# A change to a kernel

A Trainium2 kernel in raw Bass. Each change is traced through the code before it is run; then its result is given, and at the end why.

## The inputs

From the reference program:

~~~python
kernel_name = 'mk_adj_preln_d1_adj_r2_a31870'
_drawn_inputs = setup_inputs
def setup_inputs(seed: int=0):
    np.random.seed(seed)
    _w = jnp.asarray
    def _rec_inputs():
        import jax
        import jax.numpy as jnp
        _gk = jax.random.key(seed)
        x = -0.001547 + 1.001 * jax.random.normal(jax.random.fold_in(_gk, 1), (1354, 64), jnp.float32)
        _w = (1.0 + jnp.arange(1354, dtype=jnp.float32)) ** (-0.5)
        _w = _w / _w.mean()
        _pij = jnp.clip(0.0118168 * _w[:, None] * _w[None, :], 0.0, 1.0)
        _a = jax.random.uniform(jax.random.fold_in(_gk, 2), (1354, 1354)) < _pij
        _a = jnp.logical_or(_a, jnp.eye(1354, dtype=bool))
        _af = _a.astype(jnp.float32)
        _af = _af * jax.random.uniform(jax.random.fold_in(_gk, 3), (1354, 1354), jnp.float32, 0.05, 1)
        adj = _af
        return (x, adj)
    x, adj = _rec_inputs()
    def _L0_gnn_setup():
        import jax, jax.numpy as jnp
        import numpy as np
        def _laplacian(A):
            d = jnp.sum(A, axis=-1)
            dinv = 1.0 / jnp.sqrt(d)
            return A * dinv[:, None] * dinv[None, :]
        def _poly(A, theta):
            t = jax.nn.sigmoid(theta)
            N = A.shape[-1]
            P = jnp.eye(N, dtype=A.dtype)
            seg = P
            for i in range(theta.shape[0]):
                seg = seg @ A
                P = P + seg * t[i]
            return P
        key = jax.random.key(seed)
        k1, k2, k3, k4 = jax.random.split(key, 4)
        N, DIN, DOUT, K_CHEB = (2048, 64, 64, 2)
        return {'x': jax.random.normal(k1, (N, DIN), dtype=jnp.float32), 'A': jax.random.uniform(k2, (N, N), dtype=jnp.float32), 'theta': jax.random.normal(k3, (K_CHEB,), dtype=jnp.float32), 'W': jax.random.normal(k4, (DOUT, DIN), dtype=jnp.float32) / np.float32(np.sqrt(DIN)), 'b': jnp.zeros((DOUT,), dtype=jnp.float32), 'k': 4}
    _L0_gnn_all = _L0_gnn_setup()
    _L0_gnn_in = {k: v for k, v in _L0_gnn_all.items() if k in ('theta', 'W', 'b')}
    del _L0_gnn_all
    return {'x': x, 'adj': adj, 'L0_gnn_theta': _L0_gnn_in['theta'], 'L0_gnn_W': _L0_gnn_in['W'], 'L0_gnn_b': _L0_gnn_in['b']}
def setup_inputs(seed=0):
    import zlib
    import numpy as np
    out = dict(_drawn_inputs(seed))
    spreads = {'L0_gnn_b': (0.0, 0.1)}
    factors = {'L0_gnn_theta': 64.0}
    for name, (base, spread) in spreads.items():
        noise = np.random.default_rng([zlib.crc32(name.encode()), seed]).standard_normal(out[name].shape)
        drawn = base * np.exp(spread * noise) if base else spread * noise
        out[name] = jnp.asarray(drawn.astype(out[name].dtype))
    for name, factor in factors.items():
        out[name] = (out[name] * factor).astype(out[name].dtype)
    return out
~~~

## The kernel

This version passes the check below.

~~~python
from contextlib import ExitStack
import concourse.bass as bass
from concourse import mybir
def poly_graph_kernel(nc, x, adj, theta, W, b, out):
    f32, f32r, bf16, u32 = mybir.dt.float32, mybir.dt.float32r, mybir.dt.bfloat16, mybir.dt.uint32
    ALU, ACT, AX = mybir.AluOpType, mybir.ActivationFunctionType, mybir.AxisListType
    P = 128
    N, F = x.shape
    FULL = N // P
    NT = FULL + 1
    LAST = N - FULL * P
    NP = NT * P
    KEEP = 4
    EPS = 1e-5
    CH = [(c, min(c + 512, N)) for c in range(0, N, 512)]
    BLK = [range(c, min(c + 4, NT)) for c in range(0, NT, 4)]
    NC = len(BLK)
    RING = 3
    XR = 3
    HEAD = 2
    def rows(k):
        return P if k < FULL else LAST
    ctx = ExitStack()
    with ctx:
        def sb(name, shape, dt=f32):
            return ctx.enter_context(nc.sbuf_tensor(name, shape, dt))
        def sem(name):
            return ctx.enter_context(nc.semaphore(name))
        A_hi = sb("A_hi", [P, NT, N], f32r)
        A_lo = sb("A_lo", [P, NT, N], f32r)
        L_hi = sb("L_hi", [P, 2, NP], f32r)
        L_lo = sb("L_lo", [P, 2, NP], f32r)
        LT = sb("LT", [P, NP])
        row_stage = sb("row_stage", [P, 2, N])
        stream = sb("stream", [P, RING, N])
        prod = sb("prod", [P, XR, N])
        V = sb("V", [P, NP])
        vec_bc = sb("vec_bc", [P, N])
        y_out = sb("y_out", [P, NT, F])
        h = sb("h", [P, NT, F])
        ident = sb("ident", [P, P])
        t0_ident = sb("t0_ident", [P, P])
        gathered = sb("gathered", [P, KEEP, F])
        W_sb = sb("W_sb", [F, F])
        WT_sb = sb("WT_sb", [F, F])
        b_bc = sb("b_bc", [P, F])
        th = sb("th", [P, 2])
        t = sb("t", [P, 2])
        vec32 = sb("vec32", [P, 32])
        vec32T = sb("vec32T", [P, 32])
        deg = sb("deg", [P, NT])
        rdeg = sb("rdeg", [P, NT])
        s = sb("s", [P, NT])
        D = sb("D", [P, NT])
        yv = sb("yv", [P, NT])
        zv = sb("zv", [P, NT])
        deg2 = sb("deg2", [P, NT])
        w = sb("w", [P, NT])
        diag = sb("diag", [P, NT])
        c_col = sb("c_col", [P, NT])
        tmp = sb("tmp", [P, NT])
        mean = sb("mean", [P, NT])
        rstd = sb("rstd", [P, NT])
        top = sb("top", [P, 8])
        top2 = sb("top2", [P, 16])
        weight = sb("weight", [P, KEEP])
        index = sb("index", [P, 8], u32)
        xc = V[:, 0:NT * F].rearrange("p (k f) -> p k f", f=F)
        prod_flat = prod[:, :, :].rearrange("p a n -> p (a n)")
        hT = prod[0:F, 2, :]
        act_junk = prod[:, 2, :]
        head_LT = LT[:, 0:8 * P].rearrange("p (a m q) -> p a m q", m=2, q=P)
        U = [ctx.enter_context(nc.psum_tensor(f"U{i}", [P, 3 * 512], f32)) for i in range(2)]
        T = ctx.enter_context(nc.psum_tensor("T", [P, 2, 512], f32))
        hT_ps = U[1][0:F, 0:N]
        WT_ps = U[1][0:F, 3 * 512 - F:3 * 512]
        g_ps = U[1][:, 0:NT * F].rearrange("p (k f) -> p k f", f=F)
        g_dram = nc.dram_tensor("g_scratch", [N, F], f32).ap()
        vec_dram = nc.dram_tensor("vec_scratch", [NP], f32).ap()
        vec_cells = vec_dram.rearrange("(k b q) -> b k q", b=4, q=32)
        stage_in = [sem(f"stage_in{i}") for i in range(2)]
        stream_in = [sem(f"stream_in{i}") for i in range(RING + 2)]
        x_in, theta_in, small_in = sem("x_in"), sem("theta_in"), sem("small_in")
        x_padded = sem("x_padded")
        ident_zero, ident_ready = sem("ident_zero"), sem("ident_ready")
        cleared = sem("cleared")
        th_exp, t_part, t_ready, t0i_ready = sem("th_exp"), sem("t_part"), sem("t_ready"), sem("t0i_ready")
        ln_sum, ln_mean, ln_step, ln_centered = sem("ln_sum"), sem("ln_mean"), sem("ln_step"), sem("ln_centered")
        ln_var, ln_sqrt_in, ln_sqrt, ln_newton, ln_rstd, h_ready = (
            sem("ln_var"), sem("ln_sqrt_in"), sem("ln_sqrt"), sem("ln_newton"), sem("ln_rstd"), sem("h_ready"))
        hT_made, hT_copied, g_made, g_copied, g_stored = (
            sem("hT_made"), sem("hT_copied"), sem("g_made"), sem("g_copied"), sem("g_stored"))
        xb_ready = sem("xb_ready")
        deg_ready, rdeg_ready, s_ready = sem("deg_ready"), sem("rdeg_ready"), sem("s_ready")
        hi_ready, lo_ready = sem("hi_ready"), sem("lo_ready")
        T_made, T_used = sem("T_made"), sem("T_used")
        hd_scaled, hd_diag, hd_Lhi, hd_Llo = sem("hd_scaled"), sem("hd_diag"), sem("hd_Lhi"), sem("hd_Llo")
        LT_scaled, LT_ready, Lhi_ready, Llo_ready = (
            sem("LT_scaled"), sem("LT_ready"), sem("Lhi_ready"), sem("Llo_ready"))
        U_done, U_copied, tail_chunk = sem("U_done"), sem("U_copied"), sem("tail_chunk")
        rs_in, rs_sqrt, rs_step = sem("rs_in"), sem("rs_sqrt"), sem("rs_step")
        vec_col, vec_turned, vec_stored, vec_in = sem("vec_col"), sem("vec_turned"), sem("vec_stored"), sem("vec_in")
        mv_done = sem("mv_done")
        V_scaled, V_ready, top_ready, index_ready, weight_ready = (
            sem("V_scaled"), sem("V_ready"), sem("top_ready"), sem("index_ready"), sem("weight_ready"))
        gather_begun, term_added = sem("gather_begun"), sem("term_added")
        gather_in = [sem(f"gather_in{j}") for j in range(KEEP)]
        out_stored = sem("out_stored")
        def T_count(m, c):
            return 3 * m + c - 1
        streamed = list(range(HEAD, NT)) + list(range(NT)) * 2
        MV1 = NT - HEAD
        MV2 = MV1 + NT
        slots = [stream[:, i, :] for i in range(RING)] + [prod[:, i, :] for i in range(2)]
        slot_of = [n % len(slots) if n < MV1 else (n - MV1) % RING for n in range(len(streamed))]
        def occupant_before(n):
            return max((i for i in range(n) if slot_of[i] == slot_of[n]), default=None)
        def wait_streamed(engine, n):
            engine.wait_ge(stream_in[slot_of[n]], 16 * slot_of[:n + 1].count(slot_of[n]))
        block = ctx.enter_context(nc.Block())
        @block.sync
        def _(sp):
            def load_stage(m):
                sp.dma_start(row_stage[0:rows(m), m % 2, :],
                             adj[m * P:m * P + rows(m), :]).then_inc(stage_in[m % 2], 16)
            def load_stream(n):
                k = streamed[n]
                old = occupant_before(n)
                if old is not None and old < MV1:
                    sp.wait_ge(lo_ready, streamed[old] + 1)
                elif old is not None:
                    sp.wait_ge(mv_done, old - MV1 + 1)
                sp.dma_start(slots[slot_of[n]][0:rows(k), :],
                             adj[k * P:k * P + rows(k), :]).then_inc(stream_in[slot_of[n]], 16)
            def store_vector(v):
                sp.wait_ge(vec_turned, v + 1)
                for q in range(4):
                    sp.dma_start(vec_cells[q], vec32T[32 * q:32 * q + NT, :]).then_inc(vec_stored, 16)
            def broadcast_vector(v):
                sp.wait_ge(vec_stored, 64 * (v + 1))
                sp.dma_start(vec_bc[:, :], vec_dram[0:N].partition_broadcast(P)).then_inc(vec_in, 16)
            load_stage(0)
            load_stage(1)
            for n in range(MV1 + 1):
                load_stream(n)
            sp.wait_ge(lo_ready, HEAD)
            sp.wait_ge(T_made, NC + 1)
            load_stage(2)
            load_stage(3)
            store_vector(0)
            load_stream(MV1 + 1)
            broadcast_vector(0)
            for n in range(MV1 + 2, MV2 + 1):
                load_stream(n)
                if n == MV1 + 5:
                    sp.wait_ge(T_made, T_count(2, NC - 1))
                    load_stage(4)
                if n == MV1 + 8:
                    sp.wait_ge(T_made, T_count(3, NC - 1))
                    load_stage(5)
            store_vector(1)
            load_stream(MV2 + 1)
            broadcast_vector(1)
            for n in range(MV2 + 2, len(streamed)):
                load_stream(n)
            store_vector(2)
            broadcast_vector(2)
            with sp.Fori(3, FULL // 2) as pair:
                for i in range(2):
                    sp.wait_ge(T_made, 6 * pair + (3 * i - 5))
                    sp.dma_start(row_stage[:, i, :],
                                 adj[bass.ds((2 * pair + i) * P, P), :]).then_inc(stage_in[i], 16)
            sp.wait_ge(T_made, T_count(FULL - 2, NC - 1))
            load_stage(FULL)
            sp.wait_ge(term_added, KEEP * FULL)
            sp.dma_start(out[0:FULL * P, :].rearrange("(k p) f -> p k f", p=P),
                         y_out[:, 0:FULL, :]).then_inc(out_stored, 16)
            sp.wait_ge(term_added, KEEP * NT)
            sp.dma_start(out[FULL * P:N, :], y_out[0:LAST, FULL, :]).then_inc(out_stored, 16)
            sp.wait_ge(out_stored, 32)
        @block.gpsimd
        def _(pool):
            nc.gpsimd.memset(y_out[:, FULL, :], 0.0).then_inc(x_padded, 1)
            nc.gpsimd.memset(ident[:, :], 0.0).then_inc(ident_zero, 1)
            pool.wait_ge(ident_zero, 1)
            nc.gpsimd.affine_select(out=ident[:, :], in_=ident[:, :], compare_op=ALU.not_equal, fill=1.0,
                                    base=0, pattern=[[-1, P]], channel_multiplier=1).then_inc(ident_ready, 1)
            pool.wait_ge(x_in, 32)
            mean_bc = mean[:, :].unsqueeze(2).to_broadcast([P, NT, F])
            rstd_bc = rstd[:, :].unsqueeze(2).to_broadcast([P, NT, F])
            pool.wait_ge(ln_mean, 1)
            nc.gpsimd.tensor_tensor(xc, y_out[:, :, :], mean_bc, ALU.subtract).then_inc(ln_step, 1)
            pool.wait_ge(ln_step, 1)
            nc.gpsimd.tensor_tensor(h[:, :, :], xc, xc, ALU.mult).then_inc(ln_centered, 1)
            nc.gpsimd.tensor_scalar(xc, xc, 0.0, None, ALU.max).then_inc(ln_step, 1)
            pool.wait_ge(small_in, 32)
            nc.gpsimd.tensor_tensor(y_out[:, :, :], y_out[:, :, :],
                                    b_bc[:, :].unsqueeze(1).to_broadcast([P, NT, F]), ALU.add).then_inc(xb_ready, 1)
            pool.wait_ge(ln_step, 2)
            pool.wait_ge(ln_rstd, 1)
            nc.gpsimd.tensor_tensor(h[:, :, :], xc, rstd_bc, ALU.mult).then_inc(h_ready, 1)
            pool.wait_ge(g_copied, 1)
            pool.dma_start(g_dram[0:FULL * P, :].rearrange("(k p) f -> p k f", p=P),
                           h[:, 0:FULL, :]).then_inc(g_stored, 16)
            pool.dma_start(g_dram[FULL * P:N, :], h[0:LAST, FULL, :]).then_inc(g_stored, 16)
            pool.wait_ge(g_stored, 32)
            with pool.Fori(0, FULL) as r:
                pool.wait_ge(index_ready, r + 1)
                pool.sem_inc(gather_begun, 1)
                for j in range(KEEP):
                    nc.gpsimd.indirect_dma_start(
                        gathered[:, j, :], None, g_dram[:, :],
                        bass.IndirectOffsetOnAxis(ap=index[:, j:j + 1], axis=0)).then_inc(gather_in[j], 16)
            pool.wait_ge(index_ready, NT)
            for j in range(KEEP):
                nc.gpsimd.indirect_dma_start(
                    gathered[0:LAST, j, :], None, g_dram[:, :],
                    bass.IndirectOffsetOnAxis(ap=index[0:LAST, j:j + 1], axis=0)).then_inc(gather_in[j], 16)
        @block.scalar
        def _(act):
            act.dma_start(th[:, :], theta.partition_broadcast(P)).then_inc(theta_in, 16)
            act.wait_ge(theta_in, 16)
            nc.scalar.activation(t[:, :], th[:, :], ACT.Exp, scale=-1.0).then_inc(th_exp, 1)
            def row_sum(k):
                if k < HEAD:
                    act.wait_ge(stage_in[k], 16)
                    src = row_stage[:, k, :]
                else:
                    wait_streamed(act, k - HEAD)
                    src = slots[slot_of[k - HEAD]][0:rows(k), :]
                if k:
                    act.wait_ge(deg_ready, k)
                nc.scalar.activation(act_junk[0:rows(k), :], src, ACT.Copy,
                                     accum_out=deg[0:rows(k), k:k + 1]).then_inc(deg_ready, 1)
            def head_scale(k, m0, m1, count):
                kr = rows(k)
                nc.scalar.activation(head_LT[0:kr, k % 4, m0:m1, :], T[0:kr, m0:m1, (k % 4) * P:(k % 4 + 1) * P],
                                     ACT.Copy, scale=s[0:kr, k:k + 1]).then_inc(hd_scaled, 1)
                act.wait_ge(hd_scaled, count)
            def head_high(k, m0, m1):
                kr = rows(k)
                nc.scalar.activation(L_hi[0:kr, m0:m1, k * P:(k + 1) * P], head_LT[0:kr, k % 4, m0:m1, :],
                                     ACT.Copy).then_inc(hd_Lhi, 1)
            act.wait_ge(cleared, 1)
            row_sum(0)
            act.wait_ge(T_made, 1)
            act.wait_ge(s_ready, 1)
            head_scale(0, 0, 1, 1)
            act.wait_ge(hd_diag, 1)
            head_high(0, 0, 1)
            act.wait_ge(T_made, 2)
            head_scale(0, 1, 2, 2)
            head_high(0, 1, 2)
            row_sum(1)
            act.wait_ge(x_padded, 1)
            act.dma_start(y_out[:, 0:FULL, :], x[0:FULL * P, :].rearrange("(k p) f -> p k f", p=P)).then_inc(x_in, 16)
            act.dma_start(y_out[0:LAST, FULL, :], x[FULL * P:N, :]).then_inc(x_in, 16)
            act.dma_start(b_bc[:, :], b.partition_broadcast(P)).then_inc(small_in, 16)
            act.dma_start(W_sb[:, :], W).then_inc(small_in, 16)
            for k in range(1, NT):
                if k % 4 == 0:
                    act.wait_ge(T_made, k // 4 + 2)
                for i in {1: (2, 3), 2: (4, 5)}.get(k, (k + 3,)):
                    if i < NT:
                        row_sum(i)
                act.wait_ge(s_ready, k + 1)
                if k >= 4:
                    act.wait_ge(hd_Llo, k - 2)
                head_scale(k, 0, 2, k + 2)
                if k < HEAD:
                    act.wait_ge(hd_diag, k + 1)
                if k % 4 == 3 or k == NT - 1:
                    act.sem_inc(T_used, 1)
                head_high(k, 0, 2)
                if k == 6:
                    act.wait_ge(ln_sqrt_in, 1)
                    nc.scalar.activation(rstd[:, :], mean[:, :], ACT.Sqrt).then_inc(ln_sqrt, 1)
                if k == NT - 3:
                    act.wait_ge(deg_ready, NT)
                    nc.scalar.activation(D[:, :], deg[:, :], ACT.Sqrt).then_inc(rs_sqrt, 1)
            def scale_bank(c, bank):
                for k in BLK[c]:
                    ins = nc.scalar.activation(LT[0:rows(k), k * P:(k + 1) * P],
                                               T[0:rows(k), bank, (k % 4) * P:(k % 4 + 1) * P],
                                               ACT.Copy, scale=s[0:rows(k), k:k + 1])
                return ins
            def scale_tile(m, bank0):
                act.wait_ge(Llo_ready, m - 3 + NC)
                for c in range(NC):
                    act.wait_ge(T_made, 3 * m + (c - 1))
                    scale_bank(c, (bank0 + c) % 2).then_inc(T_used, 1)
            def high_tile(m, p):
                act.wait_ge(LT_ready, m - 1)
                act.wait_ge(U_done, m - 1)
                nc.scalar.activation(L_hi[:, p, :], LT[:, :], ACT.Copy).then_inc(Lhi_ready, 1)
            def copy_product(m, p, slot):
                act.wait_ge(U_done, m + 1)
                nc.scalar.activation(prod_flat[:, bass.ds(slot * N, N)],
                                     U[p][:, 0:N], ACT.Copy).then_inc(U_copied, 1)
            for c in range(NC):
                act.wait_ge(hd_Llo, (10, 12, 12)[c])
                act.wait_ge(T_made, T_count(2, c))
                scale_bank(c, c % 2).then_inc(T_used, 1)
                act.wait_ge(T_used, NC + c + 1)
                if c == 0:
                    act.wait_ge(LT_ready, 1)
                if c == NC - 1:
                    act.wait_ge(U_done, 1)
                cols = slice(BLK[c][0] * P, (BLK[c][-1] + 1) * P)
                nc.scalar.activation(L_hi[:, 0, cols], LT[:, cols], ACT.Copy).then_inc(Lhi_ready, 1)
                if c == 0:
                    copy_product(0, 0, 0)
            copy_product(1, 1, 1)
            scale_tile(3, 1)
            act.wait_ge(hT_made, 1)
            nc.scalar.activation(hT, hT_ps, ACT.Copy).then_inc(hT_copied, 1)
            nc.scalar.activation(WT_sb[:, :], WT_ps, ACT.Copy).then_inc(hT_copied, 1)
            high_tile(3, 1)
            act.wait_ge(g_made, 1)
            nc.scalar.activation(h[:, :, :], g_ps, ACT.Copy).then_inc(g_copied, 1)
            scale_tile(4, 0)
            high_tile(4, 0)
            copy_product(2, 0, 2)
            scale_tile(5, 1)
            act.wait_ge(rs_in, 1)
            nc.scalar.activation(w[:, :], deg2[:, :], ACT.Sqrt).then_inc(rs_sqrt, 1)
            def step(m, i):
                high_tile(m + (i + 1), (i + 1) % 2)
                act.wait_ge(V_scaled, m + (i - 3))
                copy_product(m + (i - 1), (i + 1) % 2, (m + (i - 1)) % XR)
            with act.Fori(2, FULL // 2 - 1) as pair:
                for i in range(2):
                    step(2 * pair, i)
                    scale_tile(2 * pair + (i + 2), i % 2)
            step(FULL - 2, 0)
            scale_tile(FULL, 0)
            step(FULL - 2, 1)
            act.wait_ge(V_scaled, FULL - 3)
            copy_product(FULL - 1, 1, (FULL - 1) % XR)
        @block.vector
        def _(dve):
            v = nc.vector
            def rsqrt_newton(dst, src, step_sem, base):
                v.reciprocal(dst, dst).then_inc(step_sem, 1)
                dve.wait_ge(step_sem, base + 1)
                v.tensor_tensor(tmp[:, :], dst, dst, ALU.mult).then_inc(step_sem, 1)
                dve.wait_ge(step_sem, base + 2)
                v.tensor_tensor(tmp[:, :], tmp[:, :], src, ALU.mult).then_inc(step_sem, 1)
                dve.wait_ge(step_sem, base + 3)
                v.tensor_scalar(tmp[:, :], tmp[:, :], -0.5, 1.5, ALU.mult, ALU.add).then_inc(step_sem, 1)
                dve.wait_ge(step_sem, base + 4)
                v.tensor_tensor(dst, dst, tmp[:, :], ALU.mult).then_inc(step_sem, 1)
                dve.wait_ge(step_sem, base + 5)
            v.memset(vec32[:, :], 0.0)
            v.memset(yv[:, :], 0.0)
            v.memset(zv[:, :], 0.0)
            v.memset(LT[:, FULL * P:NP], 0.0)
            v.memset(deg[:, :], 1.0).then_inc(cleared, 1)
            dve.wait_ge(th_exp, 1)
            v.tensor_scalar_add(t[:, :], t[:, :], 1.0).then_inc(t_part, 1)
            dve.wait_ge(t_part, 1)
            v.reciprocal(t[:, :], t[:, :]).then_inc(t_ready, 1)
            dve.wait_ge(t_ready, 1)
            dve.wait_ge(ident_ready, 1)
            v.tensor_scalar(t0_ident[:, :], ident[:, :], t[:, 0:1], None, ALU.mult).then_inc(t0i_ready, 1)
            def source(k):
                return row_stage[:, k, :] if k < HEAD else slots[slot_of[k - HEAD]][0:rows(k), :]
            def high(k):
                if k < HEAD:
                    dve.wait_ge(stage_in[k], 16)
                else:
                    wait_streamed(dve, k - HEAD)
                v.tensor_copy(A_hi[0:rows(k), k, :], source(k)).then_inc(hi_ready, 1)
            def low(k):
                dve.wait_ge(hi_ready, k + 1)
                v.tensor_tensor(A_lo[0:rows(k), k, :], source(k), A_hi[0:rows(k), k, :].bitcast(f32),
                                ALU.subtract).then_inc(lo_ready, 1)
            def scale_of(k):
                dve.wait_ge(deg_ready, k + 1)
                v.reciprocal(rdeg[:, k:k + 1], deg[:, k:k + 1]).then_inc(rdeg_ready, 1)
                dve.wait_ge(rdeg_ready, k + 1)
                v.tensor_scalar(s[:, k:k + 1], rdeg[:, k:k + 1], t[:, 1:2], None, ALU.mult).then_inc(s_ready, 1)
            def head_diagonal(k, count):
                dve.wait_ge(hd_scaled, count)
                v.tensor_tensor(head_LT[:, k, k, :], head_LT[:, k, k, :], t0_ident[:, :], ALU.add).then_inc(hd_diag, 1)
            def head_low(k, m0, m1, count):
                dve.wait_ge(hd_Lhi, count)
                kr = rows(k)
                v.tensor_tensor(L_lo[0:kr, m0:m1, k * P:(k + 1) * P], head_LT[0:kr, k % 4, m0:m1, :],
                                L_hi[0:kr, m0:m1, k * P:(k + 1) * P].bitcast(f32), ALU.subtract).then_inc(hd_Llo, 1)
            def turn_vector(n, col):
                v.tensor_copy(vec32[:, 0:NT], col).then_inc(vec_col, 1)
                dve.wait_ge(vec_col, n + 1)
                if n >= 1:
                    dve.wait_ge(vec_stored, 64 * n)
                v.transpose(vec32T[:, :], vec32[:, :]).then_inc(vec_turned, 1)
            dve.wait_ge(t0i_ready, 1)
            high(0)
            scale_of(0)
            head_diagonal(0, 1)
            low(0)
            head_low(0, 0, 1, 1)
            high(1)
            head_low(0, 1, 2, 2)
            scale_of(1)
            low(1)
            head_diagonal(1, 3)
            for k in range(1, NT):
                if k + 1 < NT:
                    high(k + 1)
                    scale_of(k + 1)
                head_low(k, 0, 2, k + 2)
                if k + 1 < NT:
                    low(k + 1)
                if k == 4:
                    dve.wait_ge(x_in, 32)
                    v.reduce_sum(mean[:, :], y_out[:, :, :], AX.X).then_inc(ln_sum, 1)
                    dve.wait_ge(ln_sum, 1)
                    v.tensor_scalar(mean[:, :], mean[:, :], 1.0 / F, None, ALU.mult).then_inc(ln_mean, 1)
                if k == 6:
                    dve.wait_ge(ln_centered, 1)
                    v.reduce_sum(mean[:, :], h[:, :, :], AX.X).then_inc(ln_var, 1)
                    dve.wait_ge(ln_var, 1)
                    v.tensor_scalar(mean[:, :], mean[:, :], 1.0 / F, EPS, ALU.mult, ALU.add).then_inc(ln_sqrt_in, 1)
                if k == 7:
                    dve.wait_ge(ln_sqrt_in, 1)
                    dve.wait_ge(ln_sqrt, 1)
                    rsqrt_newton(rstd[:, :], mean[:, :], ln_newton, 0)
                    dve.sem_inc(ln_rstd, 1)
                if k == NT - 3:
                    dve.wait_ge(rs_sqrt, 1)
                    rsqrt_newton(D[:, :], deg[:, :], rs_step, 0)
                    turn_vector(0, D[:, :])
            def add_diagonal(m):
                dve.wait_ge(T_used, 3 * m)
                v.tensor_tensor(LT[:, bass.ds(m * P, P)], LT[:, bass.ds(m * P, P)], t0_ident[:, :],
                                ALU.add).then_inc(LT_ready, 1)
            def low_L(m, p):
                dve.wait_ge(Lhi_ready, m - 2 + NC)
                v.tensor_tensor(L_lo_flat[:, bass.ds(p * NP, NP)], LT[:, :],
                                L_hi_flat[:, bass.ds(p * NP, NP)].bitcast(f32),
                                ALU.subtract).then_inc(Llo_ready, 1)
            def low_L2(c):
                cols = slice(BLK[c][0] * P, (BLK[c][-1] + 1) * P)
                dve.wait_ge(Lhi_ready, c + 1)
                v.tensor_tensor(L_lo[:, 0, cols], LT[:, cols], L_hi[:, 0, cols].bitcast(f32),
                                ALU.subtract).then_inc(Llo_ready, 1)
            L_lo_flat = L_lo[:, :, :].rearrange("p a n -> p (a n)")
            L_hi_flat = L_hi[:, :, :].rearrange("p a n -> p (a n)")
            def times_vector(n, dst, k0, k1):
                dve.wait_ge(vec_in, 16 * (n + 1))
                for k in range(k0, k1):
                    i = (MV1, MV2)[n] + k
                    wait_streamed(dve, i)
                    if NT * n + k:
                        dve.wait_ge(mv_done, NT * n + k)
                    v.tensor_tensor_reduce(out=V[0:rows(k), 0:N], in0=slots[slot_of[i]][0:rows(k), :],
                                           in1=vec_bc[0:rows(k), :], scale=1.0, scalar=0.0,
                                           op0=ALU.mult, op1=ALU.add,
                                           accum_out=dst[0:rows(k), k:k + 1]).then_inc(mv_done, 1)
            dve.wait_ge(T_used, NC + 1)
            v.tensor_tensor(LT[:, 2 * P:3 * P], LT[:, 2 * P:3 * P], t0_ident[:, :], ALU.add).then_inc(LT_ready, 1)
            low_L2(0)
            low_L2(1)
            dve.wait_ge(h_ready, 1)
            times_vector(0, yv, 0, 1)
            low_L2(2)
            times_vector(0, yv, 1, 5)
            add_diagonal(3)
            times_vector(0, yv, 5, 8)
            low_L(3, 1)
            times_vector(0, yv, 8, NT)
            dve.wait_ge(mv_done, NT)
            v.tensor_tensor(tmp[:, :], s[:, :], yv[:, :], ALU.mult).then_inc(rs_step, 1)
            dve.wait_ge(rs_step, 6)
            turn_vector(1, tmp[:, :])
            add_diagonal(4)
            low_L(4, 0)
            times_vector(1, zv, 0, NT)
            dve.wait_ge(mv_done, 2 * NT)
            v.scalar_tensor_tensor(deg2[:, :], yv[:, :], t[:, 0:1], zv[:, :], ALU.mult, ALU.add).then_inc(rs_step, 1)
            dve.wait_ge(rs_step, 7)
            v.tensor_tensor(deg2[:, :], deg2[:, :], D[:, :], ALU.mult).then_inc(rs_step, 1)
            dve.wait_ge(rs_step, 8)
            v.tensor_scalar_add(deg2[:, :], deg2[:, :], 1.0).then_inc(rs_in, 1)
            dve.wait_ge(rs_sqrt, 2)
            rsqrt_newton(w[:, :], deg2[:, :], rs_step, 8)
            v.tensor_tensor(c_col[:, :], D[:, :], w[:, :], ALU.mult).then_inc(rs_step, 1)
            dve.wait_ge(rs_step, 14)
            v.tensor_tensor(diag[:, :], c_col[:, :], deg[:, :], ALU.mult).then_inc(rs_step, 1)
            turn_vector(2, c_col[:, :])
            add_diagonal(5)
            low_L(5, 1)
            dve.wait_ge(rs_step, 15)
            dve.wait_ge(vec_in, 48)
            def add_terms(r):
                nr = P if not isinstance(r, int) else rows(r)
                yr = y_out[0:nr, :, :].rearrange("p k f -> p (k f)")[:, bass.ds(r * F, F)]
                for j in range(KEEP):
                    dve.wait_ge(gather_in[j], 16 * (r + 1))
                    if j:
                        dve.wait_ge(term_added, KEEP * r + j)
                    v.scalar_tensor_tensor(yr, gathered[0:nr, j, :], weight[0:nr, j:j + 1], yr,
                                           ALU.mult, ALU.add).then_inc(term_added, 1)
            def rank(r, slot, previous=True):
                dve.wait_ge(U_copied, r + 1)
                v.tensor_tensor(V[:, 0:N], prod_flat[:, bass.ds(slot * N, N)], vec_bc[:, :],
                                ALU.mult).then_inc(V_scaled, 1)
                dve.wait_ge(V_scaled, r + 1)
                v.scalar_tensor_tensor(V[:, bass.ds(r * P, P)], ident[:, :], diag[:, bass.ds(r, 1)],
                                       V[:, bass.ds(r * P, P)], ALU.mult, ALU.add).then_inc(V_ready, 1)
                dve.wait_ge(V_ready, r + 1)
                if previous:
                    add_terms(r - 1)
                v.max(top[:, :], V[:, 0:N]).then_inc(top_ready, 1)
                dve.wait_ge(top_ready, r + 1)
                if previous:
                    dve.wait_ge(term_added, KEEP * r)
                v.tensor_scalar(weight[:, :], top[:, 0:KEEP], c_col[:, bass.ds(r, 1)], None,
                                ALU.mult).then_inc(weight_ready, 1)
                v.max_index(index[:, :], top[:, :], V[:, 0:N]).then_inc(index_ready, 1)
                dve.wait_ge(weight_ready, r + 1)
                dve.wait_ge(index_ready, r + 1)
            rank(0, 0, previous=False)
            with dve.Fori(0, 2) as i:
                rank(2 * i + 1, (2 * i + 1) % XR)
                add_diagonal(i + 6)
                low_L(i + 6, i % 2)
                rank(2 * i + 2, (2 * i + 2) % XR)
            with dve.Fori(5, FULL - 2) as r:
                rank(r, r % XR)
                add_diagonal(r + 3)
                low_L(r + 3, (r + 1) % 2)
            rank(FULL - 2, (FULL - 2) % XR)
            rank(FULL - 1, (FULL - 1) % XR)
            r = FULL
            for n, (c0, c1) in enumerate(CH):
                dve.wait_ge(tail_chunk, n + 1)
                v.tensor_tensor(V[0:LAST, c0:c1], U[r % 2][0:LAST, c0:c1], vec_bc[0:LAST, c0:c1],
                                ALU.mult).then_inc(V_scaled, 1)
                if n == 0:
                    add_terms(r - 1)
                if n == 1:
                    dve.wait_ge(V_scaled, r + 2)
                    v.max(top2[0:LAST, 0:8], V[0:LAST, 0:c1]).then_inc(top_ready, 1)
            dve.wait_ge(V_scaled, r + 3)
            v.scalar_tensor_tensor(V[0:LAST, r * P:N], ident[0:LAST, 0:LAST], diag[0:LAST, r:r + 1],
                                   V[0:LAST, r * P:N], ALU.mult, ALU.add).then_inc(V_ready, 1)
            dve.wait_ge(V_ready, r + 1)
            v.max(top2[0:LAST, 8:16], V[0:LAST, CH[-1][0]:N]).then_inc(top_ready, 1)
            dve.wait_ge(top_ready, r + 2)
            v.max(top[0:LAST, :], top2[0:LAST, :]).then_inc(top_ready, 1)
            dve.wait_ge(top_ready, r + 3)
            v.max_index(index[0:LAST, :], top[0:LAST, :], V[0:LAST, 0:N]).then_inc(index_ready, 1)
            v.tensor_scalar(weight[0:LAST, :], top[0:LAST, 0:KEEP], c_col[0:LAST, r:r + 1], None,
                            ALU.mult).then_inc(weight_ready, 1)
            dve.wait_ge(weight_ready, r + 1)
            add_terms(r)
        @block.tensor
        def _(pe):
            mm = nc.tensor
            def transpose_bank(m_slot, c, bank):
                for k in BLK[c]:
                    ins = mm.transpose(T[0:rows(k), bank, (k % 4) * P:(k % 4 + 1) * P],
                                       row_stage[:, m_slot, k * P:k * P + rows(k)], ident[:, :])
                return ins
            def three_passes(p, k, c0, c1, cols):
                kr = rows(k)
                o = U[p][0:cols, c0:c1]
                hi = L_hi[0:kr, p, k * P:k * P + cols]
                lo = L_lo[0:kr, p, k * P:k * P + cols]
                mm.matmul(o, lo, A_hi[0:kr, k, c0:c1], start=(k == 0), stop=False)
                mm.matmul(o, hi, A_lo[0:kr, k, c0:c1], start=False, stop=False)
                return mm.matmul(o, hi, A_hi[0:kr, k, c0:c1], start=False, stop=(k == NT - 1))
            pe.wait_ge(ident_ready, 1)
            pe.wait_ge(stage_in[0], 16)
            transpose_bank(0, 0, 0).then_inc(T_made, 1)
            pe.wait_ge(stage_in[1], 16)
            transpose_bank(1, 0, 1).then_inc(T_made, 1)
            for k in range(NT):
                if k in (3, 7):
                    pe.wait_ge(T_used, k // 4 + 1)
                    transpose_bank(0, k // 4 + 1, 0)
                    transpose_bank(1, k // 4 + 1, 1).then_inc(T_made, 1)
                if k == NT - 1:
                    pe.wait_ge(stage_in[0], 32)
                    pe.wait_ge(T_used, NC)
                    transpose_bank(0, 0, 0).then_inc(T_made, 1)
                    transpose_bank(0, 1, 1).then_inc(T_made, 1)
                pe.wait_ge(lo_ready, k + 1)
                for m in range(HEAD):
                    if k == 0:
                        pe.wait_ge(hd_Llo, m + 1)
                    elif m == 0:
                        pe.wait_ge(hd_Llo, k + 2)
                    for c0, c1 in CH:
                        ins = three_passes(m, k, c0, c1, P)
                    if k == NT - 1:
                        ins.then_inc(U_done, 1)
            pe.wait_ge(T_used, NC + 1)
            transpose_bank(0, 2, 0).then_inc(T_made, 1)
            def transpose_h():
                pe.wait_ge(U_copied, 2)
                pe.wait_ge(h_ready, 1)
                for k in range(NT):
                    mm.transpose(hT_ps[:, k * P:k * P + rows(k)], h[0:rows(k), k, :], ident[0:rows(k), 0:rows(k)])
                pe.wait_ge(small_in, 32)
                mm.transpose(WT_ps, W_sb[:, :], ident[0:F, 0:F]).then_inc(hT_made, 1)
            def multiply_h():
                pe.wait_ge(hT_copied, 2)
                for k in range(NT):
                    ins = mm.matmul(g_ps[0:rows(k), k, :], hT[:, k * P:k * P + rows(k)], WT_sb[:, :],
                                    start=True, stop=True)
                ins.then_inc(g_made, 1)
            def multiply(m, p, first=False):
                if not first:
                    pe.wait_ge(Llo_ready, m - 2 + NC)
                pe.wait_ge(U_copied, m - 1)
                for n, (c0, c1) in enumerate(CH):
                    for k in range(NT):
                        if first and n == 0 and k % 4 == 0:
                            pe.wait_ge(Llo_ready, k // 4 + 1)
                        ins = three_passes(p, k, c0, c1, P)
                        for c in {(0, 1): (0,), (0, 4): (1,), (0, 8): (2,)}.get((n, k), ()):
                            if c == 0:
                                pe.wait_ge(stage_in[1 - p], 8 * m + (16 if p == 0 else 24))
                            pe.wait_ge(T_used, 3 * m + (c - 1))
                            transpose_bank(1 - p, c, (1 - p + c) % 2).then_inc(T_made, 1)
                    if first and n == 0:
                        transpose_h()
                    if first and n == 1:
                        multiply_h()
                    if n == len(CH) - 1:
                        ins.then_inc(U_done, 1)
            multiply(2, 0, first=True)
            pe.wait_ge(g_copied, 1)
            multiply(3, 1)
            with pe.Fori(2, FULL // 2) as pair:
                multiply(2 * pair, 0)
                multiply(2 * pair + 1, 1)
            m = FULL
            pe.wait_ge(Llo_ready, m - 2 + NC)
            pe.wait_ge(U_copied, m - 1)
            for c0, c1 in CH:
                for k in range(NT):
                    ins = three_passes(m % 2, k, c0, c1, LAST)
                ins.then_inc(tail_chunk, 1)
_INS = ["x", "adj", "L0_gnn_theta", "L0_gnn_W", "L0_gnn_b"]
def kernel(**inputs):
    import numpy as _np
    import concourse.bacc as _bacc
    from concourse import mybir as _mybir
    from concourse.bass_utils import run_bass_kernel_spmd as _run
    nc = _bacc.Bacc("TRN2", target_bir_lowering=False, num_devices=1)
    arrays, args = {}, []
    for name in _INS:
        a = _np.ascontiguousarray(inputs[name])
        arrays[f"in_{name}_dram"] = a
        args.append(nc.dram_tensor(f"in_{name}_dram", a.shape, _mybir.dt.from_np(a.dtype), kind="ExternalInput").ap())
    out = nc.dram_tensor("out_dram", arrays["in_x_dram"].shape, _mybir.dt.float32, kind="ExternalOutput").ap()
    poly_graph_kernel(nc, *args, out)
    r = _run(nc, [arrays], core_ids=[0])
    return r.results[0]["out_dram"]
~~~

## The check

Each version is built for the chip and then run in the instruction-level simulator with its race detector on. The run must end, and the outputs must be finite and agree with the reference within bounds. A version can fail by a data race, a semaphore race, a deadlock, NaN or inf, wrong values, a read of memory that it has not written, or a refusal by the build. The simulator fills memory that was never written with NaN and refuses most reads of bytes that still belong to an earlier tile. The race detector takes semaphore waits and drains, with what follows from them, as order. Queue order serves between TensorE's matmuls and transposes, except in the row-tile case below; on another engine it does not order a compute instruction's write after an earlier compute instruction's read, whatever the distance. It also counts as data races, when nothing orders them, two engines on one PSUM bank and 32-partition quadrant, reads included; two matmuls from different row tiles of one tiling mode into one bank and quadrant; and two Pool instructions in which different Q7 cores both read or both write the same 16 partitions, the cores being counted from each operand's start partition. A wait on an engine's compute instruction covers its earlier compute instructions. Most reads of SBUF or PSUM bytes last written under another tensor's name are refused, padding included.

## Change 1, to the kernel above

~~~diff
--- before.py
+++ after.py
@@ -16,7 +16,7 @@
     BLK = [range(c, min(c + 4, NT)) for c in range(0, NT, 4)]
     NC = len(BLK)
     RING = 3
-    XR = 3
+    XR = 4
     HEAD = 2
     def rows(k):
         return P if k < FULL else LAST
@@ -32,8 +32,9 @@
         L_lo = sb("L_lo", [P, 2, NP], f32r)
         LT = sb("LT", [P, NP])
         row_stage = sb("row_stage", [P, 2, N])
-        stream = sb("stream", [P, RING, N])
-        prod = sb("prod", [P, XR, N])
+        store = sb("store", [P, XR + RING - 1, N])
+        prod = store[:, 0:XR, :]
+        stream = [store[:, i, :] for i in (XR, XR - 1, XR + 1)]
         V = sb("V", [P, NP])
         vec_bc = sb("vec_bc", [P, N])
         y_out = sb("y_out", [P, NT, F])
@@ -65,10 +66,10 @@
         top2 = sb("top2", [P, 16])
         weight = sb("weight", [P, KEEP])
         index = sb("index", [P, 8], u32)
-        xc = V[:, 0:NT * F].rearrange("p (k f) -> p k f", f=F)
         prod_flat = prod[:, :, :].rearrange("p a n -> p (a n)")
         hT = prod[0:F, 2, :]
         act_junk = prod[:, 2, :]
+        xc = prod[:, 2, 0:NT * F].rearrange("p (k f) -> p k f", f=F)
         head_LT = LT[:, 0:8 * P].rearrange("p (a m q) -> p a m q", m=2, q=P)
         U = [ctx.enter_context(nc.psum_tensor(f"U{i}", [P, 3 * 512], f32)) for i in range(2)]
         T = ctx.enter_context(nc.psum_tensor("T", [P, 2, 512], f32))
@@ -101,8 +102,8 @@
         rs_in, rs_sqrt, rs_step = sem("rs_in"), sem("rs_sqrt"), sem("rs_step")
         vec_col, vec_turned, vec_stored, vec_in = sem("vec_col"), sem("vec_turned"), sem("vec_stored"), sem("vec_in")
         mv_done = sem("mv_done")
-        V_scaled, V_ready, top_ready, index_ready, weight_ready = (
-            sem("V_scaled"), sem("V_ready"), sem("top_ready"), sem("index_ready"), sem("weight_ready"))
+        slot_freed, V_ready, top_ready, index_ready, weight_ready = (
+            sem("slot_freed"), sem("V_ready"), sem("top_ready"), sem("index_ready"), sem("weight_ready"))
         gather_begun, term_added = sem("gather_begun"), sem("term_added")
         gather_in = [sem(f"gather_in{j}") for j in range(KEEP)]
         out_stored = sem("out_stored")
@@ -111,7 +112,7 @@
         streamed = list(range(HEAD, NT)) + list(range(NT)) * 2
         MV1 = NT - HEAD
         MV2 = MV1 + NT
-        slots = [stream[:, i, :] for i in range(RING)] + [prod[:, i, :] for i in range(2)]
+        slots = stream + [prod[:, i, :] for i in range(2)]
         slot_of = [n % len(slots) if n < MV1 else (n - MV1) % RING for n in range(len(streamed))]
         def occupant_before(n):
             return max((i for i in range(n) if slot_of[i] == slot_of[n]), default=None)
@@ -272,9 +273,6 @@
                 if k % 4 == 3 or k == NT - 1:
                     act.sem_inc(T_used, 1)
                 head_high(k, 0, 2)
-                if k == 6:
-                    act.wait_ge(ln_sqrt_in, 1)
-                    nc.scalar.activation(rstd[:, :], mean[:, :], ACT.Sqrt).then_inc(ln_sqrt, 1)
                 if k == NT - 3:
                     act.wait_ge(deg_ready, NT)
                     nc.scalar.activation(D[:, :], deg[:, :], ACT.Sqrt).then_inc(rs_sqrt, 1)
@@ -310,6 +308,8 @@
                 nc.scalar.activation(L_hi[:, 0, cols], LT[:, cols], ACT.Copy).then_inc(Lhi_ready, 1)
                 if c == 0:
                     copy_product(0, 0, 0)
+            act.wait_ge(ln_sqrt_in, 1)
+            nc.scalar.activation(rstd[:, :], mean[:, :], ACT.Sqrt).then_inc(ln_sqrt, 1)
             copy_product(1, 1, 1)
             scale_tile(3, 1)
             act.wait_ge(hT_made, 1)
@@ -326,7 +326,7 @@
             nc.scalar.activation(w[:, :], deg2[:, :], ACT.Sqrt).then_inc(rs_sqrt, 1)
             def step(m, i):
                 high_tile(m + (i + 1), (i + 1) % 2)
-                act.wait_ge(V_scaled, m + (i - 3))
+                act.wait_ge(slot_freed, m + (i - 3))
                 copy_product(m + (i - 1), (i + 1) % 2, (m + (i - 1)) % XR)
             with act.Fori(2, FULL // 2 - 1) as pair:
                 for i in range(2):
@@ -335,7 +335,7 @@
             step(FULL - 2, 0)
             scale_tile(FULL, 0)
             step(FULL - 2, 1)
-            act.wait_ge(V_scaled, FULL - 3)
+            act.wait_ge(slot_freed, FULL - 3)
             copy_product(FULL - 1, 1, (FULL - 1) % XR)
         @block.vector
         def _(dve):
@@ -412,25 +412,14 @@
                 head_low(k, 0, 2, k + 2)
                 if k + 1 < NT:
                     low(k + 1)
-                if k == 4:
-                    dve.wait_ge(x_in, 32)
-                    v.reduce_sum(mean[:, :], y_out[:, :, :], AX.X).then_inc(ln_sum, 1)
-                    dve.wait_ge(ln_sum, 1)
-                    v.tensor_scalar(mean[:, :], mean[:, :], 1.0 / F, None, ALU.mult).then_inc(ln_mean, 1)
-                if k == 6:
-                    dve.wait_ge(ln_centered, 1)
-                    v.reduce_sum(mean[:, :], h[:, :, :], AX.X).then_inc(ln_var, 1)
-                    dve.wait_ge(ln_var, 1)
-                    v.tensor_scalar(mean[:, :], mean[:, :], 1.0 / F, EPS, ALU.mult, ALU.add).then_inc(ln_sqrt_in, 1)
-                if k == 7:
-                    dve.wait_ge(ln_sqrt_in, 1)
-                    dve.wait_ge(ln_sqrt, 1)
-                    rsqrt_newton(rstd[:, :], mean[:, :], ln_newton, 0)
-                    dve.sem_inc(ln_rstd, 1)
                 if k == NT - 3:
                     dve.wait_ge(rs_sqrt, 1)
                     rsqrt_newton(D[:, :], deg[:, :], rs_step, 0)
                     turn_vector(0, D[:, :])
+            dve.wait_ge(x_in, 32)
+            v.reduce_sum(mean[:, :], y_out[:, :, :], AX.X).then_inc(ln_sum, 1)
+            dve.wait_ge(ln_sum, 1)
+            v.tensor_scalar(mean[:, :], mean[:, :], 1.0 / F, None, ALU.mult).then_inc(ln_mean, 1)
             def add_diagonal(m):
                 dve.wait_ge(T_used, 3 * m)
                 v.tensor_tensor(LT[:, bass.ds(m * P, P)], LT[:, bass.ds(m * P, P)], t0_ident[:, :],
@@ -447,6 +436,7 @@
                                 ALU.subtract).then_inc(Llo_ready, 1)
             L_lo_flat = L_lo[:, :, :].rearrange("p a n -> p (a n)")
             L_hi_flat = L_hi[:, :, :].rearrange("p a n -> p (a n)")
+            last_in_middle = max(n for n in range(len(streamed)) if slot_of[n] == 1)
             def times_vector(n, dst, k0, k1):
                 dve.wait_ge(vec_in, 16 * (n + 1))
                 for k in range(k0, k1):
@@ -454,6 +444,8 @@
                     wait_streamed(dve, i)
                     if NT * n + k:
                         dve.wait_ge(mv_done, NT * n + k)
+                    if i - 1 == last_in_middle:
+                        dve.sem_inc(slot_freed, 1)
                     v.tensor_tensor_reduce(out=V[0:rows(k), 0:N], in0=slots[slot_of[i]][0:rows(k), :],
                                            in1=vec_bc[0:rows(k), :], scale=1.0, scalar=0.0,
                                            op0=ALU.mult, op1=ALU.add,
@@ -462,10 +454,15 @@
             v.tensor_tensor(LT[:, 2 * P:3 * P], LT[:, 2 * P:3 * P], t0_ident[:, :], ALU.add).then_inc(LT_ready, 1)
             low_L2(0)
             low_L2(1)
-            dve.wait_ge(h_ready, 1)
-            times_vector(0, yv, 0, 1)
+            dve.wait_ge(ln_centered, 1)
+            v.reduce_sum(mean[:, :], h[:, :, :], AX.X).then_inc(ln_var, 1)
+            dve.wait_ge(ln_var, 1)
+            v.tensor_scalar(mean[:, :], mean[:, :], 1.0 / F, EPS, ALU.mult, ALU.add).then_inc(ln_sqrt_in, 1)
             low_L2(2)
-            times_vector(0, yv, 1, 5)
+            dve.wait_ge(ln_sqrt, 1)
+            rsqrt_newton(rstd[:, :], mean[:, :], ln_newton, 0)
+            dve.sem_inc(ln_rstd, 1)
+            times_vector(0, yv, 0, 5)
             add_diagonal(3)
             times_vector(0, yv, 5, 8)
             low_L(3, 1)
@@ -505,8 +502,8 @@
             def rank(r, slot, previous=True):
                 dve.wait_ge(U_copied, r + 1)
                 v.tensor_tensor(V[:, 0:N], prod_flat[:, bass.ds(slot * N, N)], vec_bc[:, :],
-                                ALU.mult).then_inc(V_scaled, 1)
-                dve.wait_ge(V_scaled, r + 1)
+                                ALU.mult).then_inc(slot_freed, 1)
+                dve.wait_ge(slot_freed, r + 2)
                 v.scalar_tensor_tensor(V[:, bass.ds(r * P, P)], ident[:, :], diag[:, bass.ds(r, 1)],
                                        V[:, bass.ds(r * P, P)], ALU.mult, ALU.add).then_inc(V_ready, 1)
                 dve.wait_ge(V_ready, r + 1)
@@ -537,13 +534,13 @@
             for n, (c0, c1) in enumerate(CH):
                 dve.wait_ge(tail_chunk, n + 1)
                 v.tensor_tensor(V[0:LAST, c0:c1], U[r % 2][0:LAST, c0:c1], vec_bc[0:LAST, c0:c1],
-                                ALU.mult).then_inc(V_scaled, 1)
+                                ALU.mult).then_inc(slot_freed, 1)
                 if n == 0:
                     add_terms(r - 1)
                 if n == 1:
-                    dve.wait_ge(V_scaled, r + 2)
+                    dve.wait_ge(slot_freed, r + 3)
                     v.max(top2[0:LAST, 0:8], V[0:LAST, 0:c1]).then_inc(top_ready, 1)
-            dve.wait_ge(V_scaled, r + 3)
+            dve.wait_ge(slot_freed, r + 4)
             v.scalar_tensor_tensor(V[0:LAST, r * P:N], ident[0:LAST, 0:LAST], diag[0:LAST, r:r + 1],
                                    V[0:LAST, r * P:N], ALU.mult, ALU.add).then_inc(V_ready, 1)
             dve.wait_ge(V_ready, r + 1)
@@ -572,31 +569,54 @@
                 mm.matmul(o, lo, A_hi[0:kr, k, c0:c1], start=(k == 0), stop=False)
                 mm.matmul(o, hi, A_lo[0:kr, k, c0:c1], start=False, stop=False)
                 return mm.matmul(o, hi, A_hi[0:kr, k, c0:c1], start=False, stop=(k == NT - 1))
+            def keep_busy(n):
+                for _ in range(n):
+                    mm.matmul(U[1][:, 0:P], ident[:, :], ident[:, :], start=True, stop=True)
             pe.wait_ge(ident_ready, 1)
+            keep_busy(8)
             pe.wait_ge(stage_in[0], 16)
             transpose_bank(0, 0, 0).then_inc(T_made, 1)
+            keep_busy(6)
             pe.wait_ge(stage_in[1], 16)
             transpose_bank(1, 0, 1).then_inc(T_made, 1)
+            keep_busy(4)
+            def first_block():
+                hi, lo = L_hi[:, 0, 0:P], L_lo[:, 0, 0:P]
+                pe.wait_ge(hd_Lhi, 1)
+                for c0, c1 in CH:
+                    mm.matmul(U[0][:, c0:c1], hi, A_hi[:, 0, c0:c1], start=True, stop=False)
+                pe.wait_ge(lo_ready, 1)
+                for c0, c1 in CH:
+                    mm.matmul(U[0][:, c0:c1], hi, A_lo[:, 0, c0:c1], start=False, stop=False)
+                pe.wait_ge(hd_Llo, 1)
+                for c0, c1 in CH:
+                    mm.matmul(U[0][:, c0:c1], lo, A_hi[:, 0, c0:c1], start=False, stop=False)
             for k in range(NT):
-                if k in (3, 7):
-                    pe.wait_ge(T_used, k // 4 + 1)
-                    transpose_bank(0, k // 4 + 1, 0)
-                    transpose_bank(1, k // 4 + 1, 1).then_inc(T_made, 1)
                 if k == NT - 1:
                     pe.wait_ge(stage_in[0], 32)
                     pe.wait_ge(T_used, NC)
                     transpose_bank(0, 0, 0).then_inc(T_made, 1)
                     transpose_bank(0, 1, 1).then_inc(T_made, 1)
-                pe.wait_ge(lo_ready, k + 1)
+                if k:
+                    pe.wait_ge(lo_ready, k + 1)
                 for m in range(HEAD):
-                    if k == 0:
-                        pe.wait_ge(hd_Llo, m + 1)
+                    if k == 0 and m == 1:
+                        pe.wait_ge(hd_Llo, 2)
+                    elif k == 0:
+                        pass
                     elif m == 0:
                         pe.wait_ge(hd_Llo, k + 2)
-                    for c0, c1 in CH:
-                        ins = three_passes(m, k, c0, c1, P)
+                    if (k, m) == (0, 0):
+                        first_block()
+                    else:
+                        for c0, c1 in CH:
+                            ins = three_passes(m, k, c0, c1, P)
                     if k == NT - 1:
                         ins.then_inc(U_done, 1)
+                    if k in (2, 6) and m == 0:
+                        pe.wait_ge(T_used, k // 4 + 1)
+                        transpose_bank(0, k // 4 + 1, 0)
+                        transpose_bank(1, k // 4 + 1, 1).then_inc(T_made, 1)
             pe.wait_ge(T_used, NC + 1)
             transpose_bank(0, 2, 0).then_inc(T_made, 1)
             def transpose_h():
~~~

### Trace

1. Hunks in order.
 - `XR` 3→4. `stream` and `prod` become views of one `store` of 6 rows: `prod` is rows 0..3, `stream` is rows 4, 3, 5.
 - `xc` moves from `V` to `prod` row 2. `V_scaled` is renamed `slot_freed`. `slots` now takes `stream` as its first list.
 - ScalarE's `rstd` Sqrt moves behind the tile-2 loop, and `step` waits on `slot_freed`.
 - VectorE's layer-norm parts leave the head loop. The `h_ready` wait goes. `times_vector` gains a `sem_inc`, and the rank and tail counts rise by one.
 - TensorE gains `keep_busy` on U[1] and `first_block` on U[0]. The head transposes move from k=3,7 to k=2,6.

2. Sizes: N=1354, FULL=10, LAST=74, NT=11, NC=3, MV1=9, MV2=20, 31 streamed loads. `store` holds 4+3-1=6 rows, as the old 3+3 did, so there is no growth. `slots` is rows [4,3,5,0,1]. `prod_flat` merges four contiguous rows, and all names lie under `store`, so no byte changes tensor name. The `stream` comprehension has the form already used in `slots`, and the AP slicing the form already used for `hT`.

3. Row 3 is both stream slot 1 and product slot 3: can product 3 land on a live stream row? `slot_of[n]==1` holds for n=1, 6, 10, 13, ..., 28, so `last_in_middle`=28. The increment comes at i=29 (n=1, k=9), after `dve.wait_ge(mv_done, NT * n + k)` = 20. The reduce for i=28 is number 28-9+1=20, so it has completed, and the load it read has landed too. Loads 29 and 30 go to slots 2 and 0, which are rows 5 and 4. The `sem_inc` is a sequencer instruction, which by the Trainium skill's PSUM page does not wait for engine work; here the `mv_done` wait ahead of it supplies completion.

4. Counts of `slot_freed`: 1 from `sem_inc`, then rank r makes it r+2, matching `dve.wait_ge(slot_freed, r + 2)`.
 - Product q goes to slot q%4 and waits for q-2. q=3 waits 1 (stream row free). q=4 waits 2 (rank 0 has read row 0). Middle trip q=6 waits 4 (rank 2). Last, q=9 waits `FULL - 3`=7, which is rank 5, the earlier user of row 1.
 - The tail starts at 11: chunks give 12, 13, 14, and its waits are r+3=13 and r+4=14.
 All increments come from VectorE in queue order, and the `sem_inc` lies many waits ahead of rank 0. The counts match exactly.

5. Row 2 is shared by `act_junk`, `xc`, `hT` and product 2. Does `xc` meet a late row sum? Pool writes `xc` after `ln_mean`, which VectorE now issues after its head loop, where `scale_of(10)` waited for `deg_ready` 11. All row sums are done. Does `hT` overwrite `xc` too early? ScalarE waits `hT_made`; TensorE issued that after `h_ready`, which is Pool's last read of `xc`. Product 2 follows `g_made`, so `hT` has been read. Row 2 is never a DMA slot.

6. The removed `dve.wait_ge(h_ready, 1)` protected `V`, which held `xc`; `V` now has no Pool user. It also came before VectorE's use of `y_out`, which Pool updates with the bias and which no `xb_ready` wait guards. Is `add_terms` still ordered? It waits `gather_in`. Those gathers are issued after Pool's `g_copied` wait, and `g_copied` follows `g_made` and TensorE's `h_ready` wait. The `h_ready` instruction comes after the bias add in Pool's queue, and waiting on it covers earlier Pool instructions. The chain holds.

7. Layer-norm order. `mean` is rewritten by the second `reduce_sum` after `ln_centered`, so Pool's reading of `mean_bc` is over. The dropped `ln_sqrt_in` wait before Newton is implied by `ln_sqrt`, since ScalarE waited on `ln_sqrt_in` first. `tmp` is now used by the D Newton first, and that helper ends with a wait for `base + 5`. `h` is rewritten only after `ln_rstd`, hence after VectorE's reduction of it.

8. Is there a cycle around the moved Sqrt? ScalarE reaches it after c=2, which needs `hd_Llo` 12, T_made 7 and U_done 1. TensorE gives T_made 7 after T_used 4, which is ScalarE's c=0 scaling. VectorE meanwhile does the tile-2 diagonal, `low_L2(0)`, `low_L2(1)`, then `ln_centered`, which Pool supplies from `ln_mean` and `x_in` alone. `ln_sqrt_in` is therefore issued before `low_L2(2)`, whose Lhi_ready 3 comes from ScalarE's c=2, ahead of its Sqrt. TensorE's `multiply(2)` then gets Llo_ready 3. Its c=2 transpose waits T_used 7, from `scale_tile(3)`, which needs `copy_product(1)` (U_done 2, already given) and Llo_ready 3. `transpose_h` waits `h_ready`, which needs `ln_rstd`, issued before `times_vector`. `high_tile(3)` waits LT_ready 2, from `add_diagonal(3)` at T_used 9, and TensorE makes those banks before `transpose_h`. `low_L(3)` follows. No cycle appears.

9. The moved transposes: at k=2, m=0 TensorE waits T_used 1, which ScalarE gives at its k=3. That needs `s_ready` 4, row sums through 6 and T block 0, and nothing from TensorE after T_made 2. Row 6 is load n=4, a fresh slot. ScalarE's k=4 then gets T_made 3. At k=6 the wait is T_used 2, from ScalarE's k=7; row sum 10 is load 8, which waits lo_ready 6, a VectorE step independent of TensorE. ScalarE's `sem_inc(T_used)` follows its own `hd_scaled` wait, so its reads of T are complete before TensorE writes those banks. T_made still reaches 4 and releases `load_stage(2)`.

10. `first_block`: does `hd_Lhi` 1 also cover A_hi row 0? `head_high(0, 0, 1)` follows ScalarE's `hd_diag` wait, and `head_diagonal(0)` is behind `high(0)` in VectorE's queue; waiting on a compute instruction covers earlier compute ones. A_lo waits `lo_ready` 1 and L_lo waits `hd_Llo` 1. Each of three banks gets one start=True, then two adds, so no bit is cleared mid-group. The m=1, k=0 path waits `hd_Llo` 2.

11. `keep_busy` multiplies fp32 `ident` (after `ident_ready`) into U[1] bank 0. No other engine touches U[1] then, and (k=0, m=1) restarts the bank with start=True. The matmuls use all 128 rows, so TensorE queue order serves.

12. Weighing: the riskiest access is product 3 entering row 3, closed by the `mv_done` 20 wait before `sem_inc`. The second is the lost `h_ready` wait, closed by the `gather_in` chain. No fault was found, so the forecast is a pass.

Verdict before the run: it passes the check (chance of passing: 88 in 100).

### Result

The version passed the check.

## Why change 1 passed

A near version failed with a data race:

~~~text
RaceCondition: Single-core race (core 0)
WRITE(store) without proper synchronization with prior op WRITE(store) which is Pool instruction #11, but this WRITE is only synchronized with Pool instructions through #10.
Prior Instruction I-193 :  PL TensorScalarPtr out=[dt.float32@store_set+1354:[[8124, 128], [1, 704]]] in=[dt.float32@store_set+1354:[[8124, 128], [1, 704]], 0] op0=AluOpType.max reverse0=False op1=AluOpType.bypass reverse1=False apply_transpose=False is_tensor_scalar_addr=False is_scalar_tensor_tensor=False is_tensor_tensor_scan=False negate_second_output=False  update:S[ln_step]++1
[cut]
~~~

From that version to this one:

~~~diff
--- before.py
+++ after.py
@@ -70,5 +70,5 @@
         hT = prod[0:F, 2, :]
         act_junk = prod[:, 2, :]
-        xc = prod[:, 1, 0:NT * F].rearrange("p (k f) -> p k f", f=F)
+        xc = prod[:, 2, 0:NT * F].rearrange("p (k f) -> p k f", f=F)
         head_LT = LT[:, 0:8 * P].rearrange("p (a m q) -> p a m q", m=2, q=P)
         U = [ctx.enter_context(nc.psum_tensor(f"U{i}", [P, 3 * 512], f32)) for i in range(2)]
~~~

Row 2 of `store` holds in turn `act_junk`, then `xc`, `hT` and product 2. Pool first writes `xc` after `ln_mean`. VectorE issues that instruction only after the head loop, where `scale_of(10)` waited for `deg_ready` 11, so the row sums are over.

The easiest place to break is the first overwrite of `xc`. The next writer is ScalarE's copy to `hT`, behind `act.wait_ge(hT_made, 1)`. TensorE raises `hT_made` only after `pe.wait_ge(h_ready, 1)`, and `h_ready` is on Pool's last instruction that reads `xc`. Product 2 comes later still.

The near version put `xc` in row 1. The message's prior write is at `store_set+1354` with 704 columns, which is Pool's `max` over `xc` in that row. The message omits the later write; it is likely `copy_product(1, 1, 1)`. Before that copy ScalarE waits `ln_sqrt_in`, which VectorE raises behind `ln_centered`. That covers Pool's square of `xc` but not the `max` issued after it, which agrees with "only synchronized with Pool instructions through #10". Pool's later product with `rstd_bc` would also be uncovered (not run). In the kernel before the change `xc` lay in `V`, which no product copy writes.

The deciding rule comes from the check: a wait on an engine's compute instruction covers its earlier compute instructions, not later ones.

The trace in hindsight. The forecast was right. Step 5 decided it: it lists the users of row 2 and closes the overwrite of `xc` through `hT_made` and `h_ready`, the chain that row 1 lacked in the near version.

One clause of step 9 is false: `lo_ready` 6 is not independent of TensorE. VectorE issues `low(5)` after `head_low(4)`, which waits for `hd_Lhi` 6, and ScalarE raises that at its k=4 only after T_made 3. TensorE gives T_made 3 at k=2, before its wait at k=6, so the step's conclusion that nothing blocks still holds.

Step 12 ranks another access as riskiest, while the near version's fault lay in the row chosen for `xc`. For this version the simulator's pass settles the doubts of step 7 on the layer-norm order and of step 8 on a cycle around the moved Sqrt. It does not settle them for a chip.

To carry over. When a scratch view moves onto a row of a shared ring, find the next writer of that row and check that its wait covers the scratch's last access, since a semaphore raised by an earlier Pool instruction does not cover the `max` queued after it.
